# Two-way cross-attention block followed by a top-4 mixture-of-experts layer

A Trainium2 kernel in raw Bass, and a series of changes to it. Each change is traced through the code, then its result is given.

Stage A is a software pipeline over the batches: attention, residual, layer norm and router, with the middle rows stored to `mid_rows` and the routed rows scattered to `x_rows` by expert. Stage B runs over groups of 256 rows. The sync engine loads `xg`, the tensor engine transposes and multiplies, the scalar and vector engines evacuate high and low parts, and the gpsimd engine scatters `y_out` to `y_rows`. A final loop on the vector engine adds the four expert rows of each token, scaled by `share`, onto `z[b]`, and the scalar engine stores the sum. The stack-allocated `later` and `last` buffers share SBUF bytes, and hand-written semaphores order every engine and DMA.

## The inputs

The reference program's inputs, by name, type and shape:

~~~text
x: float32 [32, 256, 256]
ctx_1024: float32 [32, 256, 256]
L0_xattn_Wq1: float32 [256, 512]
L0_xattn_Wk1: float32 [256, 512]
L0_xattn_Wv1: float32 [256, 512]
L0_xattn_Wq2: float32 [256, 512]
L0_xattn_Wk2: float32 [256, 512]
L0_xattn_Wv2: float32 [256, 512]
L0_xattn_alpha_attn: float32 []
L0_xattn_Wout: float32 [512, 256]
L0_xattn_bout: float32 [256]
L0_ffn_gate_w: float32 [16, 256]
L0_ffn_w1: float32 [16, 256, 128]
L0_ffn_w3: float32 [16, 256, 128]
L0_ffn_w2: float32 [16, 128, 256]
~~~

## The kernel

This version passes the check below. Parts that the changes do not touch are left out, as marked.

~~~python
import math
from contextlib import ExitStack
import concourse.bass as bass
from concourse import mybir
F32 = mybir.dt.float32
F32R = mybir.dt.float32r
U32 = mybir.dt.uint32
I32 = mybir.dt.int32
BF16 = mybir.dt.bfloat16
ALU = mybir.AluOpType
ACT = mybir.ActivationFunctionType
AX = mybir.AxisListType
P = 128
TOP_K = 4
EPS = 1e-5
HEAD_DIM = 64
def wait_alone(eng, sem, count):
    eng.wait_ge(sem, count)
    eng.nop(nofuse=True)
def flat(ap):
    names = " ".join("abcd"[:len(ap.shape) - 1])
    return ap.rearrange(f"p {names} -> p ({names})")
def spread(ap, axis, shape):
    return ap.unsqueeze(axis).to_broadcast(shape)
def wait(eng, sem, count):
    if isinstance(count, int) and count <= 0:
        return
    eng.wait_ge(sem, count)
def xattn_moe_kernel(nc, x, ctx, Wq1, Wk1, Wv1, Wq2, Wk2, Wv2, alpha_attn, Wout, bout,
                     gate_w, w1, w3, w2, out):
    B, S, D = x.shape
    INNER = Wq1.shape[1]
    E, _, I = w1.shape
    KT = D // P
    ST = S // P
    PAIRS = INNER // P
    STEPS = 2 * PAIRS
    PROJS = 6 * INNER * KT // 512
    LOWS = PROJS * 2 // 3
    SCALE = HEAD_DIM ** -0.5
    TOKENS = B * S
    TT = TOKENS // P
    GROUP = 2 * P
    REGION = TOKENS + GROUP
    ROW = D + 4
    GROUPS = TOKENS * TOP_K // GROUP + E
    MOST = TOKENS // GROUP
    DUMP = TOKENS * TOP_K
    PIECE = KT * INNER
    LOADS = 8
    Z_AHEAD = 24
    TC = -(-GROUPS // P)
    assert S == 2 * P and D == 2 * P and INNER == 4 * P and I == P and B >= 4 and B % 4 == 0
    assert math.frexp(SCALE)[0] == 0.5
    assert GROUPS % LOADS == 0 and GROUPS >= 3 * LOADS
    ROUTER_STEPS = 20
    x_rows = nc.dram_tensor("x_rows", [E * REGION + E * GROUP, ROW], F32, kind="Internal").ap()
    y_rows = nc.dram_tensor("y_rows", [DUMP + 2 * E * GROUP, D], F32, kind="Internal").ap()
    mid_rows = nc.dram_tensor("mid_rows", [TOKENS, D], F32, kind="Internal").ap()
    group_table = nc.dram_tensor("group_table", [2, TC * P], I32, kind="Internal").ap()
    with ExitStack() as stack:
        def sb(name, shape, dt=F32, stack=stack):
            return stack.enter_context(nc.sbuf_tensor(name, shape, dt))
        def ps(name, shape, dt=F32, stack=stack):
            return stack.enter_context(nc.psum_tensor(name, shape, dt))
        def sem(name):
            return stack.enter_context(nc.semaphore(name))
        PROJ = [Wq2, Wk2, Wv2, Wk1, Wq1, Wv1]
# ... lines 69 to 88 left out
        with ExitStack() as a:
# ... lines 90 to 116 left out
            top = small("top", [P, ST, 8])
            topi = small("topi", [P, ST, 8], U32)
            topf = small("topf", [P, ST, TOP_K])
            tsum = small("tsum", [P, ST])
            trec = small("trec", [P, ST])
            onehot = small("onehot", [P, ST, TOP_K, E])
            chosen = small("chosen", [P, ST, E])
            chosen_b = small("chosen_b", [P, ST, E], BF16)
            place = small("place", [P, ST, E])
            slotf = small("slotf", [P, ST, TOP_K])
            slot_i = small("slot_i", [P, ST, TOP_K], I32)
        with ExitStack() as later:
            with ExitStack() as loading:
                late_slots = [sb(f"late_slot{i}", [P, PIECE], stack=loading)[:, :] for i in range(E // 2 + E // 4)]
            z_ahead = [sb(f"z_ahead{i}", [P, ST, D], stack=later) for i in range(Z_AHEAD)]
            wgu_lo = sb("wgu_lo", [P, E, KT, 2, I], F32R, later)
            wdn_lo = sb("wdn_lo", [P, E, D], F32R, later)
            wgu = [wgu_hi, wgu_lo]
            wdn = [wdn_hi, wdn_lo]
            xg = [sb(f"xg{i}", [P, 2, ROW], stack=later) for i in range(LOADS)]
            xgT = [[sb(f"xgT_hi{i}", [P, 2, KT, P], F32R, later), sb(f"xgT_lo{i}", [P, 2, KT, P], F32R, later)]
                   for i in range(2)]
            gated = [sb(f"gated{i}", [P, 2, I], stack=later) for i in range(2)]
            actT = [[sb(f"actT_hi{i}", [P, 2, P], F32R, later), sb(f"actT_lo{i}", [P, 2, P], F32R, later)]
                    for i in range(2)]
            y_out = [sb(f"y_out{i}", [P, 2, D], stack=later) for i in range(4)]
            plan = lambda name, shape, dt=F32: sb(name, shape, dt, later)
            count = plan("count", [P, E])
            over = plan("over", [P, E, MOST])
            ngroups = plan("ngroups", [P, E])
            trin = plan("trin", [P, E, E])
            ends = plan("ends", [P, E])
            past = plan("past", [P, TC, E])
            pastn = plan("pastn", [P, TC, E])
            texp = plan("texp", [P, TC])
            tstart = plan("tstart", [P, TC])
            trow = plan("trow", [P, TC])
            table = plan("table", [P, 2, TC], I32)
            base_i = plan("base_i", [P, E], I32)
        with ExitStack() as last:
            sb("z_held", [P, Z_AHEAD * ST * D], stack=last)
            y_in = [sb(f"y_in{i}", [P, ST, TOP_K, D], stack=last) for i in range(4)]
            z = z_ahead + [sb(f"z{b}", [P, ST, D], stack=last) for b in range(Z_AHEAD, B)]
        with ExitStack() as a:
            p_s = ps("p_s", [P, 4, 2 * S], stack=a)
            p_pt = ps("p_pt", [P, 2, 2 * S], stack=a)
            p_av = ps("p_av", [P, 2 * S], stack=a)
            p_x = ps("p_x", [P, 2 * S], stack=a)
        p_xt = ps("p_xt", [P, 2, 2, KT, P])
        p_gu = ps("p_gu", [P, 2, 2, 2 * I])
        p_at = ps("p_at", [P, 2, 512])
        p_y = ps("p_y", [P, 2, 2, D])
        sems = {}
        def new(*names):
            for n in names:
                sems[n] = sem(n)
            return [sems[n] for n in names] if len(names) > 1 else sems[names[0]]
        LATE_SLOTS = len(late_slots)
        early_in = [sem(f"early_in{i}") for i in range(4)]
        middle_in = [sem(f"middle_in{i}") for i in range(2)]
        late_in = [sem(f"late_in{i}") for i in range(LATE_SLOTS)]
        wout_in = new("wout_in")
        const_in, x_landed, ctx_landed, mid_stored, rows_sent, pads_sent = new(
            "const_in", "x_landed", "ctx_landed", "mid_stored", "rows_sent", "pads_sent")
        table_out, table_in = new("table_out", "table_in")
        xg_in = [sem(f"xg_in{i}") for i in range(LOADS)]
        y_sent = [sem(f"y_sent{i}") for i in range(4)]
        y_back = [sem(f"y_back{i}") for i in range(4)]
        z_back = sem("z_back")
        out_stored = sem("out_stored")
        consts_set, al_set, early_hi, early_lo, middle_hi, late_lo, gate_t, gate_hi, gate_lo = new(
            "consts_set", "al_set", "early_hi", "early_lo", "middle_hi", "late_lo", "gate_t", "gate_hi", "gate_lo")
        ctx_t, x_t, rowsT_hi, rowsT_lo, proj_done, proj_out = new(
            "ctx_t", "x_t", "rowsT_hi_set", "rowsT_lo_set", "proj_done", "proj_out")
        proj_lo = new("proj_lo")
        scores_done, nmx_set, exp_done, inv_set, normed_p = new(
            "scores_done", "nmx_set", "exp_done", "inv_set", "normed_p")
        pt_done, pt_out_a, pt_out_b, av_done, attn_out, outp_done, mid_set = new(
            "pt_done", "pt_out_a", "pt_out_b", "av_done", "attn_out", "outp_done", "mid_set")
        stats_set, mv_set, ve_set, rstd_set, ln1_set, ln2_set, x_res_set = new(
            "stats_set", "mv_set", "ve_set", "rstd_set", "ln1_set", "ln2_set", "x_res_set")
        moe_t, moeT_hi, moeT_lo, logits_done, logits_read, router_step, router_exp, places_done, copies_set = new(
# ... lines 199 to 211 left out
        def gate_up_source(e, slot):
            v = slot.rearrange("p (e k g i) -> p e k g i", e=2, k=KT, g=2)
            return [(v[:, :, :, g, :], w[e:e + 2].rearrange("e (k p) i -> p e k i", p=P))
                    for g, w in enumerate((w1, w3))]
        def down_source(e, slot):
            return [(slot.rearrange("p (e n) -> p e n", e=4), w2[e:e + 4].rearrange("e p n -> p e n"))]
        EARLY = len(PROJ)
        QUERIES = (0, 4)
        LOAD_ORDER = (0, 1, 4, 3, 5, 2)
# ... lines 221 to 233 left out
        MIDDLE = len(middle)
# ... lines 235 to 241 left out
        LATE = len(late)
        def arrived(pieces, slots, n):
            return 16 * sum(len(pieces[m][1]) for m in range(n % slots, n + 1, slots))
        def norm1(b):
            return 1 if isinstance(b, int) and b == 0 else 2 * b
        def norm2(b, cur):
            return 2 * b + 1 if cur else 2 * b
        N_CONST = 3
        EARLY_BEFORE = {0: (0, 1, 2), 3: (3,), 2: (4,), 8: (5,)}
        MIDDLE_BEFORE = {0: {9: 0, 10: 1, 1: 2, 4: 3}, 1: {3: 8, 8: 9, 9: 10, 1: 11}}
        MIDDLE_STEPS = {3: 4, 4: 5, 5: 6, 6: 7}
        assert EARLY == 6 and MIDDLE == 12 and STEPS == 8
        ORDER = (0, 3, 2, 8, 6, 9, 10, 11, 1, 7, 4, 5)
        LOW_ORDER = tuple(n for n in ORDER if n not in (4, 5, 10, 11))
        def nth(n):
            return ORDER.index(n) + 1
        def nth_low(n):
            return LOW_ORDER.index(n) + 1
        def nth_scores(u):
            return (2, 1)[u] if u < 2 else u + 1
        def proj_bank(n):
            if n < 6:
                return p_s[:, (0, 2, 1, 3, 0, 1)[n], :]
            return (p_x[:, :], p_s[:, 3, :], p_s[:, 2, :], p_pt[:, 0, :], p_av[:, :], p_pt[:, 1, :])[n - 6]
        block = stack.enter_context(nc.Block())
        def stage_a(eng, body):
            body(-1, True, False, False, False)
            body(0, True, True, False, False)
            body(1, True, True, True, False)
            with eng.Fori(2, B - 1) as b:
                body(b, True, True, True, True)
            body(B - 1, False, True, True, True)
            body(B, False, False, True, True)
            body(B + 1, False, False, False, True)
        def stage_b(eng, body, before=0, after=3):
            for j in range(-before, LOADS):
                body(j, j % LOADS)
            with eng.Fori(1, GROUPS // LOADS - 1) as q:
                for r in range(LOADS):
                    body(LOADS * q + r, r)
            for j in range(GROUPS - LOADS, GROUPS + after):
                body(j, j % LOADS)
        def exists(j):
            return not isinstance(j, int) or 0 <= j < GROUPS
        def pad(eng, row, n, groups):
            to = x_rows[bass.ds(row, groups * GROUP), :].rearrange("(n p) d -> p n d", p=P)
            eng.dma_start(to[:, :, 0:D], spread(bias[:, :], 1, [P, 2 * groups, D])).then_inc(pads_sent, 16)
            eng.dma_start(to[:, :, D:D + 1].bitcast(I32), flat(pad_target[:, n:n + groups, :]).unsqueeze(2),
                          allow_slow_non_contiguous=True).then_inc(pads_sent, 16)
        def pad_experts(eng, experts):
            for e in experts:
                row = eng.value_load(base_i[0:1, e:e + 1], min_val=e * REGION, max_val=e * REGION + TOKENS)
                pad(eng, row, e, 1)
        @block.sync
        def _(sp):
# ... lines 297 to 300 left out
            def load_piece(pieces, n, arrivals):
                for dst, src in pieces[n][1]:
                    sp.dma_start(dst, src).then_inc(arrivals[n % len(arrivals)], 16)
# ... lines 304 to 312 left out
            def iteration(b, load, store):
# ... lines 314 to 316 left out
                if store:
                    sp.wait_ge(mid_set, b)
                    sp.dma_start(mid_dram[b - 1], x_mid[:, :, :]).then_inc(mid_stored, 16)
                if load:
                    sp.wait_ge(ln1_set, b + 1)
# ... lines 322 to 340 left out
            pad_experts(sp, range(0, E, 2))
            sp.wait_ge(table_out, 16)
            sp.dma_start(table_row[:, :, :], group_table.rearrange("(a v) n -> a v n", a=1)).then_inc(table_in, 16)
            sp.wait_ge(rows_sent, 16 * ST * TOP_K * B)
            sp.wait_ge(pads_sent, 32 * (E + 1))
            sp.wait_ge(table_in, 16)
            def load_group(j, r):
                row = sp.value_load(table_row[0:1, 0, bass.ds(j, 1)], min_val=0, max_val=E * REGION + (E - 1) * GROUP)
                sp.dma_start(xg[r][:, :, 0:D + 1],
                             x_rows[bass.ds(row, GROUP), 0:D + 1].rearrange("(n p) d -> p n d", p=P)).then_inc(xg_in[r], 16)
            for r in range(LOADS):
                load_group(r, r)
            def next_group(q, r):
                wait_alone(sp, xg_t, LOADS * (q - 1) + r + 1)
                sp.wait_ge(y_sent[r % 4], 32 * (2 * q + r // 4 - 1))
                load_group(LOADS * q + r, r)
            def load_z(b, landed):
                sp.dma_start(z[b][:, :, :], mid_dram[b]).then_inc(landed, 16)
            sp.wait_ge(mid_stored, 16 * B)
            sp.wait_ge(late_lo, LATE)
            for q in range(1, Z_AHEAD // LOADS + 1):
                for r in range(LOADS):
                    next_group(q, r)
                    load_z(LOADS * (q - 1) + r, z_back)
            with sp.Fori(Z_AHEAD // LOADS + 1, GROUPS // LOADS) as q:
                for r in range(LOADS):
                    next_group(q, r)
            for i in range(4):
                sp.wait_ge(y_sent[i], 32 * (GROUPS // 4))
            for b in range(B):
                if b >= 4:
                    sp.wait_ge(z_step, ST * TOP_K * (b - 3))
                sp.dma_start(y_in[b % 4][:, :, :, :], y_dram[b]).then_inc(y_back[b % 4], 16)
                if b >= Z_AHEAD:
                    load_z(b, y_back[b % 4])
        @block.gpsimd
        def _(pool):
            for t in (ident, before, ones, routed):
                v = t[tuple([slice(None)] * len(t.shape))]
                pool.memset(v, 1.0 if t is ones or t is before else 0.0).then_inc(consts_set, 1)
            pool.wait_ge(consts_set, 4)
            pool.affine_select(out=ident[:, :], in_=ident[:, :], compare_op=ALU.not_equal, fill=1.0,
                               base=0, pattern=[[-1, P]], channel_multiplier=1).then_inc(consts_set, 1)
            pool.affine_select(out=before[:, :], in_=before[:, :], compare_op=ALU.is_gt, fill=0.0,
                               base=0, pattern=[[1, P]], channel_multiplier=-1).then_inc(consts_set, 1)
            pool.iota(pad_target[:, :, :], [[GROUP, 2 * E], [P, 2]], base=DUMP, channel_multiplier=1).then_inc(consts_set, 1)
            pool.memset(mhalf[:, :], -0.5).then_inc(consts_set, 1)
# ... lines 388 to 398 left out
            def rsqrt(n):
                pool.wait_ge(ve_set, n)
                pool.tensor_tensor(rstd[:, :], ve[:, :], mhalf[:, :], ALU.pow).then_inc(rstd_set, 1)
            def send(i):
                t, k = i // TOP_K, i % TOP_K
                pool.indirect_dma_start(x_rows, bass.IndirectOffsetOnAxis(ap=slot_i[:, t, k:k + 1], axis=0),
                                        routed[:, t, k, :], None).then_inc(rows_sent, 16)
            def normalise(b, u):
                pool.wait_ge(inv_set, STEPS * b + u + 1)
                pr, rc = probs[u % 2], inv[u % 2]
                for h, t in ((0, 0), (0, 1), (1, 0), (1, 1)):
                    g = 2 * h + t
                    pool.tensor_tensor(pr[:, h, t, :], pr[:, h, t, :], rc[:, g:g + 1].to_broadcast([P, S]),
                                       ALU.mult).then_inc(normed_p, 1)
            def iteration(b, nxt, cur, prev, old):
# ... lines 414 to 426 left out
                if cur:
                    wait(pool, mid_set, b)
                    pool.wait_ge(x_landed, 16 * (b + 1))
                    pool.tensor_tensor(x_res[:, :, :], x_in[:, :, :], spread(bias[:, :], 1, [P, ST, D]),
# ... lines 431 to 434 left out
            def return_group(j, r):
                if exists(j):
                    wait_alone(pool, y_set, j + 1)
                    for i in range(2):
                        pool.indirect_dma_start(
                            y_rows, bass.IndirectOffsetOnAxis(ap=xg[r][:, i, D:D + 1].bitcast(I32), axis=0),
                            y_out[r % 4][:, i, :], None).then_inc(y_sent[r % 4], 16)
            stage_b(pool, return_group, after=0)
        @block.scalar
        def _(act):
# ... lines 445 to 449 left out
            def early_piece(n):
                act.wait_ge(early_in[n % 4], arrived(early, 4, n))
                slot, _, hi, _, factor = early[n]
                act.activation(hi, slot, ACT.Copy, scale=factor).then_inc(early_hi, 1)
            def middle_piece(n):
                act.wait_ge(middle_in[n % 2], arrived(middle, 2, n))
                act.copy(middle[n][2], middle[n][0]).then_inc(middle_hi, 1)
            def value_evac(b, n, d):
                await_bank(b, n)
                act.activation(val[d][:, n % 2, :], proj_bank(n), ACT.Copy,
                               scale=alphas[:, d:d + 1]).then_inc(proj_out, 1)
            def proj_evac(b, n, dst):
                await_bank(b, n)
                act.copy(dst, proj_bank(n)).then_inc(proj_out, 1)
            def await_bank(b, n):
                if isinstance(b, int) and b == 0:
                    for m in EARLY_BEFORE.get(n, ()):
                        early_piece(m)
                if isinstance(b, int) and n in MIDDLE_BEFORE.get(b, ()):
                    middle_piece(MIDDLE_BEFORE[b][n])
                act.wait_ge(proj_done, PROJS * b + nth(n))
            def probsT_out(b, u):
                act.wait_ge(pt_done, 2 * (STEPS * b + u) + 1)
                wait(act, av_done, STEPS * b + u)
                act.copy(flat(probsT[:, 0, :, :]), p_pt[:, 0, :]).then_inc(pt_out_a, 1)
            def attn_evac(b, p):
                act.wait_ge(av_done, STEPS * b + 2 * p + 2)
                act.copy(attnT[:, p, :], p_av[:, 0:S]).then_inc(attn_out, 1)
            def exps(b, u):
                act.wait_ge(nmx_set, STEPS * b + u + 1)
                wait(act, pt_done, 2 * (STEPS * b + u - 1))
                wait(act, inv_set, STEPS * b + u - 1)
                for g in range(4):
                    h, t = g // 2, g % 2
                    act.activation(probs[u % 2][:, h, t, :], p_s[:, 2 * (u % 2) + h, t * S:(t + 1) * S], ACT.Exp,
                                   bias=nmx[u % 2][:, g:g + 1],
                                   accum_out=sums[u % 2][:, g:g + 1]).then_inc(exp_done, 1)
            def iteration(b, nxt, cur, prev, old):
# ... lines 488 to 513 left out
                if prev:
                    act.wait_ge(moe_t, pb + 1)
                    wait(act, logits_done, pb)
                    act.copy(flat(moeT[0][:, :, :]), p_pt[:, 1, :]).then_inc(moeT_hi, 1)
                if cur:
# ... lines 519 to 543 left out
                if prev:
                    act.wait_ge(logits_read, pb + 1)
                    wait(act, router_step, ROUTER_STEPS * pb)
                    act.activation(pexp[:, :, :], lexp[:, :, :], ACT.Exp).then_inc(router_exp, 1)
                if cur:
                    probsT_out(b, 5)
                    exps(b, 7)
            def middle_step(b, u):
                if isinstance(b, int) and b == 0:
                    middle_piece(MIDDLE_STEPS[u])
            def context_hi(b):
                act.wait_ge(ctx_t, b + 1)
                act.copy(flat(rowsT[0][0][:, :, :]), p_x[:, :]).then_inc(rowsT_hi, 1)
            def copies(m, t):
                act.wait_ge(ln2_set, m + 1)
                ins = act.copy(routed[:, t, 1:TOP_K, 0:D], spread(routed[:, t, 0, 0:D], 1, [P, TOP_K - 1, D]))
                if t == ST - 1:
                    ins.then_inc(copies_set, 1)
            stage_a(act, iteration)
            act.wait_ge(plan_step, 15)
            pad_experts(act, range(1, E, 2))
            def group(j, r):
                if exists(j - 1):
                    i = (r + 1) % 2
                    act.wait_ge(gu_done, j)
                    wait(act, act_t, j - 2)
                    act.activation(gated[i][:, :, :], p_gu[:, i, :, 0:I], ACT.Tanh, scale=0.5).then_inc(tanh_done, 1)
                if exists(j - 2):
                    i = r % 2
                    act.wait_ge(act_t, j - 1)
                    wait(act, down_done, j - 3)
                    act.copy(flat(actT[i][0][:, :, :]), p_at[:, i, 0:2 * P]).then_inc(actT_hi, 1)
                if exists(j - 3):
                    i, o = (r + 1) % 2, (r + 1) % 4
                    act.wait_ge(down_done, j - 2)
                    wait(act, y_sent[o], 8 * (j - 3 - o))
                    act.copy(flat(y_out[o][:, :, :]), flat(p_y[:, i, :, :])).then_inc(y_set, 1)
                if exists(j + 1):
                    i = (r + 1) % 2
                    act.wait_ge(xg_t, j + 2)
                    wait(act, gu_done, j)
                    act.copy(flat(xgT[i][0][:, :, :, :]), flat(p_xt[:, i, :, :, :])).then_inc(xgT_hi, 1)
            stage_b(act, group, before=1, after=3)
            for b in range(B):
                act.wait_ge(z_step, ST * TOP_K * (b + 1))
                act.dma_start(out_dram[b], z[b][:, :, :]).then_inc(out_stored, 16)
            act.wait_ge(out_stored, 16 * B)
        @block.vector
        def _(dve):
            dve.wait_ge(al_set, 1)
            dve.tensor_scalar(alphas[:, 0:1], al[:, 1:2], 0.5, 0.5, ALU.mult, ALU.add).then_inc(al_set, 1)
            dve.tensor_scalar(alphas[:, 1:2], al[:, 1:2], -0.5, 0.5, ALU.mult, ALU.add).then_inc(al_set, 1)
            dve.wait_ge(gate_hi, 1)
            dve.tensor_tensor(wgate[:, :, 1, :], p_x[:, 0:KT * E].rearrange("p (k e) -> p k e", k=KT),
                              wgate[:, :, 0, :].bitcast(F32), ALU.subtract).then_inc(gate_lo, 1)
            dve.wait_ge(consts_set, 15)
            def probsT_out(b, u):
                dve.wait_ge(pt_done, 2 * (STEPS * b + u) + 2)
                wait(dve, av_done, STEPS * b + u)
                dve.tensor_copy(flat(probsT[:, 1, :, :]), p_pt[:, 1, :]).then_inc(pt_out_b, 1)
            def norm_stats(n, src):
                for t in range(ST):
                    last = dve.bn_stats(stats[:, t, :], src[:, t, :])
                last.then_inc(stats_set, 1)
                wait_alone(dve, stats_set, n)
                for t in range(ST):
                    last = dve.bn_aggr(mv[:, t, :], stats[:, t, :])
                last.then_inc(mv_set, 1)
                dve.wait_ge(mv_set, n)
                dve.tensor_scalar(ve[:, :], mv[:, :, 1], EPS, None, ALU.add).then_inc(ve_set, 1)
            def norm_apply(n, src, dst, done):
                dve.wait_ge(rstd_set, n)
                for t in range(ST):
                    last = dve.tensor_scalar(dst(t), src[:, t, :], mv[:, t, 0:1], rstd[:, t:t + 1],
                                             ALU.subtract, ALU.mult)
                last.then_inc(done, 1)
            def read_logits(m):
                step = ROUTER_STEPS * m
                parts = p_x[:, 0:2 * ST * E].rearrange("p (t a e) -> p t e a", t=ST, a=2)
                dve.wait_ge(logits_done, m + 1)
                dve.tensor_reduce(lsum[:, :, :], parts, AX.X, ALU.add).then_inc(router_step, 1)
                dve.wait_ge(router_step, step + 1)
                dve.tensor_reduce(lmax[:, :], lsum[:, :, :], AX.X, ALU.max).then_inc(router_step, 1)
                dve.wait_ge(router_step, step + 2)
                dve.tensor_tensor(lexp[:, :, :], lsum[:, :, :], spread(lmax[:, :], 2, [P, ST, E]),
                                  ALU.subtract).then_inc(logits_read, 1)
            def router_top(m):
                step = ROUTER_STEPS * m
                wait_alone(dve, router_exp, m + 1)
                for t in range(ST):
                    dve.max(top[:, t, :], pexp[:, t, :]).then_inc(router_step, 1)
                dve.wait_ge(router_step, step + 4)
                dve.tensor_reduce(tsum[:, :], top[:, :, 0:TOP_K], AX.X, ALU.add).then_inc(router_step, 1)
                for t in range(ST):
                    dve.max_index(topi[:, t, :], top[:, t, :], pexp[:, t, :]).then_inc(router_step, 1)
            def router_onehot(m):
                step = ROUTER_STEPS * m
                TE = [P, ST, TOP_K, E]
                dve.wait_ge(router_step, step + 7)
                dve.tensor_copy(topf[:, :, :], topi[:, :, 0:TOP_K]).then_inc(router_step, 1)
                dve.reciprocal(trec[:, :], tsum[:, :]).then_inc(router_step, 1)
                dve.wait_ge(router_step, step + 9)
# ... lines 646 to 650 left out
            def router_chosen(m):
                step = ROUTER_STEPS * m
                dve.wait_ge(router_step, step + 11)
                dve.tensor_reduce(chosen[:, :, :], onehot[:, :, :, :].rearrange("p t k e -> p t e k"), AX.X,
                                  ALU.add).then_inc(router_step, 1)
                dve.wait_ge(router_step, step + 12)
                dve.tensor_copy(chosen_b[:, :, :], chosen[:, :, :]).then_inc(router_step, 1)
            def route(m):
                step = ROUTER_STEPS * m
                TE = [P, ST, TOP_K, E]
# ... lines 661 to 675 left out
            def row_max(b, u):
                dve.wait_ge(scores_done, STEPS * b + nth_scores(u))
                i = u % 2
                wait(dve, exp_done, 4 * (STEPS * b + u - 1))
                dve.tensor_reduce(nmx[i][:, :], p_s[:, 2 * i:2 * i + 2, :].rearrange("p h (t k) -> p (h t) k", t=ST),
                                  AX.X, ALU.max, negate=True).then_inc(nmx_set, 1)
            def normalise(b, u):
                i = u % 2
                dve.wait_ge(exp_done, 4 * (STEPS * b + u + 1))
                wait(dve, normed_p, 4 * (STEPS * b + u - 1))
                dve.reciprocal(inv[i][:, :], sums[i][:, :]).then_inc(inv_set, 1)
            def context_lo(b):
                dve.wait_ge(rowsT_hi, 2 * b + 1)
                dve.tensor_tensor(flat(rowsT[0][1][:, :, :]), p_x[:, :],
                                  flat(rowsT[0][0][:, :, :]).bitcast(F32), ALU.subtract).then_inc(rowsT_lo, 1)
            def proj_rest(b, n, dst):
                if isinstance(b, int) and b == 0:
                    for m in EARLY_BEFORE.get(n, ()):
                        dve.wait_ge(early_hi, m + 1)
                        slot, _, hi, lo, factor = early[m]
                        dve.scalar_tensor_tensor(lo, slot, factor, hi.bitcast(F32),
                                                 ALU.mult, ALU.subtract).then_inc(early_lo, 1)
                dve.wait_ge(proj_out, PROJS * b + nth(n))
                dve.tensor_tensor(flat(dst[1]), proj_bank(n), flat(dst[0]).bitcast(F32), ALU.subtract).then_inc(proj_lo, 1)
            def half(parts, i):
                return [t[:, 2 * i:2 * i + 2, :] for t in parts]
            def iteration(b, nxt, cur, prev, old):
# ... lines 703 to 716 left out
                if cur:
                    dve.wait_ge(rowsT_hi, 2 * b + 2)
                    dve.tensor_tensor(flat(rowsT[1][1][:, :, :]), p_av[:, :],
                                      flat(rowsT[1][0][:, :, :]).bitcast(F32), ALU.subtract).then_inc(rowsT_lo, 1)
                if old:
                    route(b - 2)
# ... lines 723 to 733 left out
                if prev:
                    dve.wait_ge(outp_done, pb + 1)
                    dve.wait_ge(x_res_set, pb + 1)
                    wait(dve, mid_stored, 16 * pb)
                    dve.tensor_tensor(flat(x_mid[:, :, :]), p_x[:, :], flat(x_res[:, :, :]),
                                      ALU.add).then_inc(mid_set, 1)
# ... lines 740 to 746 left out
                if prev:
                    wait(dve, rows_sent, 16 * ST * TOP_K * pb)
                    norm_apply(norm2(b, cur), x_mid, lambda t: routed[:, t, 0, 0:D], ln2_set)
                if cur:
                    proj_rest(b, 1, half(qT[0], 1))
                    proj_rest(b, 7, half(kT[0], 1))
                if prev:
                    dve.wait_ge(moeT_hi, pb + 1)
                    dve.tensor_tensor(flat(moeT[1][:, :, :]), p_pt[:, 1, :],
                                      flat(moeT[0][:, :, :]).bitcast(F32), ALU.subtract).then_inc(moeT_lo, 1)
                if nxt:
                    dve.wait_ge(x_landed, 16 * (b + 2))
# ... lines 759 to 778 left out
            def planned(ins):
                n_steps[0] += 1
                ins.then_inc(plan_step, 1)
                dve.wait_ge(plan_step, n_steps[0])
            TE = [P, TC, E]
# ... lines 784 to 794 left out
            planned(dve.tensor_reduce(tstart[:, :], pastn[:, :, :], AX.X, ALU.add))
            planned(dve.tensor_tensor(tstart[:, :], group_no[:, :], tstart[:, :], ALU.subtract))
            planned(dve.tensor_scalar(trow[:, :], texp[:, :], float(REGION), None, ALU.mult))
            planned(dve.tensor_copy(base_i[:, :], base[:, :]))
            planned(dve.scalar_tensor_tensor(trow[:, :], tstart[:, :], float(GROUP), trow[:, :], ALU.mult, ALU.add))
            dve.tensor_scalar(table[:, 1, :], texp[:, :], float(E - 1), None, ALU.min)
            planned(dve.tensor_copy(table[:, 0, :], trow[:, :]))
            for n in range(LATE):
                dve.wait_ge(late_in[n], arrived(late, LATE_SLOTS, n))
                slot, _, hi, lo = late[n]
                dve.tensor_tensor(lo, slot, hi.bitcast(F32), ALU.subtract).then_inc(late_lo, 1)
            def group(j, r):
                if exists(j - 1):
                    i = (r + 1) % 2
                    dve.wait_ge(tanh_done, j)
                    dve.scalar_tensor_tensor(gated[i][:, :, :], gated[i][:, :, :], 1.0, p_gu[:, i, :, 0:I],
                                             ALU.add, ALU.mult).then_inc(gate_step, 1)
                    dve.wait_ge(gate_step, j)
                    dve.tensor_tensor(gated[i][:, :, :], p_gu[:, i, :, I:2 * I], gated[i][:, :, :],
                                      ALU.mult).then_inc(act_set, 1)
                if exists(j - 2):
                    i = r % 2
                    dve.wait_ge(actT_hi, j - 1)
                    wait(dve, down_done, j - 3)
                    dve.tensor_tensor(flat(actT[i][1][:, :, :]), p_at[:, i, 0:2 * P],
                                      flat(actT[i][0][:, :, :]).bitcast(F32), ALU.subtract).then_inc(actT_lo, 1)
                if exists(j + 1):
                    i = (r + 1) % 2
                    dve.wait_ge(xgT_hi, j + 2)
                    wait(dve, gu_done, j)
                    dve.tensor_tensor(flat(xgT[i][1][:, :, :, :]), flat(p_xt[:, i, :, :, :]),
                                      flat(xgT[i][0][:, :, :, :]).bitcast(F32), ALU.subtract).then_inc(xgT_lo, 1)
            stage_b(dve, group, before=1, after=2)
            for b in range(B):
                dve.wait_ge(y_back[b % 4], 16 * (b // 4 + 1 + max(0, (b - Z_AHEAD) // 4 + 1)))
                if b == 0:
                    dve.wait_ge(z_back, 16 * Z_AHEAD)
                for k in range(TOP_K):
                    for t in range(ST):
                        if k:
                            dve.wait_ge(z_step, ST * TOP_K * b + ST * k + t - 1)
                        dve.scalar_tensor_tensor(z[b][:, t, :], y_in[b % 4][:, t, k, :],
                                                 share[:, ST * b + t, k:k + 1], z[b][:, t, :],
                                                 ALU.mult, ALU.add).then_inc(z_step, 1)
        @block.tensor
        def _(pe):
            pe.wait_ge(consts_set, 15)
            pe.wait_ge(const_in, 16 * N_CONST)
            for k in range(KT):
                last = pe.transpose(p_x[:, k * E:(k + 1) * E], gate_rows[:, k * P:(k + 1) * P], ident[0:E, 0:E])
            last.then_inc(gate_t, 1)
            PASSES = ((0, 0), (0, 1), (1, 0))
            def transpose_rows(dst, src):
                for k in range(KT):
                    for t in range(ST):
                        mm = pe.transpose(dst[:, k * S + t * P:k * S + (t + 1) * P],
                                          src(t)[:, k * P:(k + 1) * P], ident[:, :])
                return mm
# ... lines 853 to 862 left out
            def project_rows(n, w, t):
                i = 0
                for k in range(KT):
                    for r, a in PASSES:
                        mm = pe.matmul(proj_bank(n), rowsT[w // 3][r][:, k, t * P:(t + 1) * P], wp[a][:, w, k, :],
                                       start=(i == 0), stop=(i == 5))
                        i += 1
                mm.then_inc(proj_done, 1)
            def project(b, n):
# ... lines 872 to 875 left out
                if n == 0:
                    wait(pe, exp_done, 4 * (STEPS * b - 1))
                elif n == 3:
                    wait(pe, exp_done, 4 * STEPS * b)
                elif n == 6:
                    if not isinstance(b, int) or b >= 2:
                        pe.wait_ge(router_step, ROUTER_STEPS * (b - 2) + 15)
                elif n == 9:
                    wait(pe, pt_out_a, STEPS * b)
                elif n == 10:
                    wait(pe, attn_out, PAIRS * b)
                elif n == 11:
                    wait(pe, pt_out_b, STEPS * b)
                elif n == 1:
                    pe.wait_ge(exp_done, 4 * (STEPS * b + 2))
# ... lines 891 to 951 left out
            def context_t(b):
                pe.wait_ge(ctx_landed, 16 * (b + 1))
                if isinstance(b, int) and b == 0:
                    pe.wait_ge(gate_lo, 1)
                elif isinstance(b, int) and b == 1:
                    pe.wait_ge(proj_lo, nth_low(6))
                else:
                    pe.wait_ge(mid_set, b - 1)
                transpose_rows(p_x, lambda t: rows[:, t, :]).then_inc(ctx_t, 1)
            def rows_t(b):
                pe.wait_ge(ln1_set, b + 1)
                wait(pe, attn_out, PAIRS * b - 1)
                transpose_rows(p_av, lambda t: rows[:, t, :]).then_inc(x_t, 1)
            def moe_rows_t(m, cur):
                pe.wait_ge(ln2_set, m + 1)
                pe.wait_ge(pt_out_b, STEPS * (m + 1) + (1 if cur else 0))
                transpose_rows(p_pt[:, 1, :], lambda t: routed[:, t, 0, 0:D]).then_inc(moe_t, 1)
# ... lines 969 to 993 left out
            def places(m):
                pe.wait_ge(router_step, ROUTER_STEPS * m + 13)
                pe.matmul(p_x[:, 64:64 + E], before[:, :], chosen_b[:, 0, :], start=True, stop=True)
                pe.matmul(p_x[:, 64 + E:64 + 2 * E], before[:, :], chosen_b[:, 1, :], start=True, stop=False)
                pe.matmul(p_x[:, 64 + E:64 + 2 * E], ones[:, :], chosen_b[:, 0, :], start=False, stop=True)
                pe.matmul(p_x[:, 96:96 + E], ones[:, :], chosen_b[:, 0, :], start=True, stop=False)
                pe.matmul(p_x[:, 96:96 + E], ones[:, :], chosen_b[:, 1, :], start=False,
                          stop=True).then_inc(places_done, 1)
# ... lines 1002 to 1064 left out
            pe.wait_ge(middle_hi, MIDDLE)
            pe.wait_ge(late_lo, LATE)
            def expert_of(j):
                return pe.value_load(table_row[0:1, 1, bass.ds(j, 1)], min_val=0, max_val=E - 1)
            experts = {}
            def group(j, r):
                if exists(j - 2) and r < 2:
                    experts[(r - 2) % LOADS] = expert_of(j - 2)
                if exists(j + 1):
                    i = (r + 1) % 2
                    pe.wait_ge(xg_in[(r + 1) % LOADS], xg_loads(j + 1, r + 1))
                    wait(pe, xgT_lo, j)
                    for n in range(2):
                        for k in range(KT):
                            mm = pe.transpose(p_xt[:, i, n, k, :], xg[(r + 1) % LOADS][:, n, k * P:(k + 1) * P], ident[:, :])
                    mm.then_inc(xg_t, 1)
                if exists(j):
                    i = r % 2
                    experts[r] = expert_of(j)
                    pe.wait_ge(xgT_lo, j + 1)
                    wait(pe, act_set, j - 1)
                    for n in range(2):
                        m = 0
                        for k in range(KT):
                            for h, a in PASSES:
                                mm = pe.matmul(p_gu[:, i, n, :], xgT[i][h][:, n, k, :],
                                               wgu[a][:, bass.ds(experts[r], 1), k, :, :].rearrange("p e g i -> p (e g i)"),
                                               start=(m == 0), stop=(m == 5))
                                m += 1
                    mm.then_inc(gu_done, 1)
                if exists(j - 1):
                    i = (r + 1) % 2
                    pe.wait_ge(act_set, j)
                    wait(pe, actT_lo, j - 2)
                    for n in range(2):
                        mm = pe.transpose(p_at[:, i, n * P:(n + 1) * P], gated[i][:, n, :], ident[:, :])
                    mm.then_inc(act_t, 1)
                if exists(j - 2):
                    i = r % 2
                    pe.wait_ge(actT_lo, j - 1)
                    wait(pe, y_set, j - 3)
                    for n in range(2):
                        for m, (h, a) in enumerate(PASSES):
                            mm = pe.matmul(p_y[:, i, n, :], actT[i][h][:, n, :],
                                           wdn[a][:, bass.ds(experts[(r - 2) % LOADS], 1), :].rearrange("p e d -> p (e d)"),
                                           start=(m == 0), stop=(m == 2))
                    mm.then_inc(down_done, 1)
            def xg_loads(j, r):
                return 16 // LOADS * (j - r % LOADS) + 16
            stage_b(pe, group, before=1, after=2)
_INS = ['x', 'ctx_1024', 'L0_xattn_Wq1', 'L0_xattn_Wk1', 'L0_xattn_Wv1', 'L0_xattn_Wq2', 'L0_xattn_Wk2',
        'L0_xattn_Wv2', 'L0_xattn_alpha_attn', 'L0_xattn_Wout', 'L0_xattn_bout', 'L0_ffn_gate_w', 'L0_ffn_w1',
        'L0_ffn_w3', 'L0_ffn_w2']
def kernel(**inputs):
# ... lines 1119 to 1124 left out
    for name in _INS:
        a = _np.ascontiguousarray(inputs[name])
        arrays[f"in_{name}_dram"] = a
        args.append(nc.dram_tensor(f"in_{name}_dram", a.shape, _mybir.dt.from_np(a.dtype), kind="ExternalInput").ap())
    shape = _np.shape(inputs["x"])
    args.append(nc.dram_tensor("out_0_dram", shape, _mybir.dt.float32, kind="ExternalOutput").ap())
# ... lines 1131 to 1134 left out
~~~

## The check

Each version is built for the chip and then run in the instruction-level simulator with its race detector on. The run must end, and the outputs must be finite and agree with the reference within bounds. A version can fail by a data race (a PSUM bank conflict among them), a semaphore race, a deadlock, NaN or inf, wrong values, a read of memory that it has not written, or a refusal by the build. The simulator fills memory that was never written with NaN and refuses most reads of bytes that still belong to an earlier tile.

## Change 1, to the kernel above

~~~diff
--- before.py
+++ after.py
@@ -126,9 +126,7 @@
             slotf = small("slotf", [P, ST, TOP_K])
             slot_i = small("slot_i", [P, ST, TOP_K], I32)
         with ExitStack() as later:
-            with ExitStack() as loading:
-                late_slots = [sb(f"late_slot{i}", [P, PIECE], stack=loading)[:, :] for i in range(E // 2 + E // 4)]
-            z_ahead = [sb(f"z_ahead{i}", [P, ST, D], stack=later) for i in range(Z_AHEAD)]
+            late_slots = [sb(f"late_slot{i}", [P, PIECE], stack=later)[:, :] for i in range(E // 2 + E // 4)]
             wgu_lo = sb("wgu_lo", [P, E, KT, 2, I], F32R, later)
             wdn_lo = sb("wdn_lo", [P, E, D], F32R, later)
             wgu = [wgu_hi, wgu_lo]
@@ -154,9 +152,8 @@
             table = plan("table", [P, 2, TC], I32)
             base_i = plan("base_i", [P, E], I32)
         with ExitStack() as last:
-            sb("z_held", [P, Z_AHEAD * ST * D], stack=last)
             y_in = [sb(f"y_in{i}", [P, ST, TOP_K, D], stack=last) for i in range(4)]
-            z = z_ahead + [sb(f"z{b}", [P, ST, D], stack=last) for b in range(Z_AHEAD, B)]
+            z = [sb(f"z{i}", [P, ST, D], stack=last) for i in range(4)]
         with ExitStack() as a:
             p_s = ps("p_s", [P, 4, 2 * S], stack=a)
             p_pt = ps("p_pt", [P, 2, 2 * S], stack=a)
@@ -182,8 +179,7 @@
         xg_in = [sem(f"xg_in{i}") for i in range(LOADS)]
         y_sent = [sem(f"y_sent{i}") for i in range(4)]
         y_back = [sem(f"y_back{i}") for i in range(4)]
-        z_back = sem("z_back")
-        out_stored = sem("out_stored")
+        out_stored = [sem(f"out_stored{i}") for i in range(4)]
         consts_set, al_set, early_hi, early_lo, middle_hi, late_lo, gate_t, gate_hi, gate_lo = new(
             "consts_set", "al_set", "early_hi", "early_lo", "middle_hi", "late_lo", "gate_t", "gate_hi", "gate_lo")
         ctx_t, x_t, rowsT_hi, rowsT_lo, proj_done, proj_out = new(
@@ -350,29 +346,23 @@
                              x_rows[bass.ds(row, GROUP), 0:D + 1].rearrange("(n p) d -> p n d", p=P)).then_inc(xg_in[r], 16)
             for r in range(LOADS):
                 load_group(r, r)
-            def next_group(q, r):
-                wait_alone(sp, xg_t, LOADS * (q - 1) + r + 1)
-                sp.wait_ge(y_sent[r % 4], 32 * (2 * q + r // 4 - 1))
-                load_group(LOADS * q + r, r)
-            def load_z(b, landed):
-                sp.dma_start(z[b][:, :, :], mid_dram[b]).then_inc(landed, 16)
-            sp.wait_ge(mid_stored, 16 * B)
-            sp.wait_ge(late_lo, LATE)
-            for q in range(1, Z_AHEAD // LOADS + 1):
+            with sp.Fori(1, GROUPS // LOADS) as q:
                 for r in range(LOADS):
-                    next_group(q, r)
-                    load_z(LOADS * (q - 1) + r, z_back)
-            with sp.Fori(Z_AHEAD // LOADS + 1, GROUPS // LOADS) as q:
-                for r in range(LOADS):
-                    next_group(q, r)
+                    wait_alone(sp, xg_t, LOADS * (q - 1) + r + 1)
+                    sp.wait_ge(y_sent[r % 4], 32 * (2 * q + r // 4 - 1))
+                    load_group(LOADS * q + r, r)
             for i in range(4):
                 sp.wait_ge(y_sent[i], 32 * (GROUPS // 4))
-            for b in range(B):
-                if b >= 4:
-                    sp.wait_ge(z_step, ST * TOP_K * (b - 3))
-                sp.dma_start(y_in[b % 4][:, :, :, :], y_dram[b]).then_inc(y_back[b % 4], 16)
-                if b >= Z_AHEAD:
-                    load_z(b, y_back[b % 4])
+            sp.wait_ge(mid_stored, 16 * B)
+            for r in range(4):
+                sp.dma_start(y_in[r][:, :, :, :], y_dram[r]).then_inc(y_back[r], 16)
+                sp.dma_start(z[r][:, :, :], mid_dram[r]).then_inc(y_back[r], 16)
+            if B > 4:
+                with sp.Fori(1, B // 4) as q:
+                    for r in range(4):
+                        sp.wait_ge(out_stored[r], 16 * q)
+                        sp.dma_start(y_in[r][:, :, :, :], y_dram[4 * q + r]).then_inc(y_back[r], 16)
+                        sp.dma_start(z[r][:, :, :], mid_dram[4 * q + r]).then_inc(y_back[r], 16)
         @block.gpsimd
         def _(pool):
             for t in (ident, before, ones, routed):
@@ -584,10 +574,16 @@
                     wait(act, gu_done, j)
                     act.copy(flat(xgT[i][0][:, :, :, :]), flat(p_xt[:, i, :, :, :])).then_inc(xgT_hi, 1)
             stage_b(act, group, before=1, after=3)
-            for b in range(B):
-                act.wait_ge(z_step, ST * TOP_K * (b + 1))
-                act.dma_start(out_dram[b], z[b][:, :, :]).then_inc(out_stored, 16)
-            act.wait_ge(out_stored, 16 * B)
+            for r in range(4):
+                act.wait_ge(z_step, ST * TOP_K * (r + 1))
+                act.dma_start(out_dram[r], z[r][:, :, :]).then_inc(out_stored[r], 16)
+            if B > 4:
+                with act.Fori(1, B // 4) as q:
+                    for r in range(4):
+                        act.wait_ge(z_step, ST * TOP_K * (4 * q + r + 1))
+                        act.dma_start(out_dram[4 * q + r], z[r][:, :, :]).then_inc(out_stored[r], 16)
+            for r in range(4):
+                act.wait_ge(out_stored[r], 16 * (B // 4))
         @block.vector
         def _(dve):
             dve.wait_ge(al_set, 1)
@@ -825,17 +821,21 @@
                     dve.tensor_tensor(flat(xgT[i][1][:, :, :, :]), flat(p_xt[:, i, :, :, :]),
                                       flat(xgT[i][0][:, :, :, :]).bitcast(F32), ALU.subtract).then_inc(xgT_lo, 1)
             stage_b(dve, group, before=1, after=2)
-            for b in range(B):
-                dve.wait_ge(y_back[b % 4], 16 * (b // 4 + 1 + max(0, (b - Z_AHEAD) // 4 + 1)))
-                if b == 0:
-                    dve.wait_ge(z_back, 16 * Z_AHEAD)
+            def total(b, r, loads):
+                dve.wait_ge(y_back[r], loads)
                 for k in range(TOP_K):
                     for t in range(ST):
                         if k:
                             dve.wait_ge(z_step, ST * TOP_K * b + ST * k + t - 1)
-                        dve.scalar_tensor_tensor(z[b][:, t, :], y_in[b % 4][:, t, k, :],
-                                                 share[:, ST * b + t, k:k + 1], z[b][:, t, :],
+                        dve.scalar_tensor_tensor(z[r][:, t, :], y_in[r][:, t, k, :],
+                                                 share[:, bass.ds(ST * b + t, 1), k], z[r][:, t, :],
                                                  ALU.mult, ALU.add).then_inc(z_step, 1)
+            for r in range(4):
+                total(r, r, 32)
+            if B > 4:
+                with dve.Fori(1, B // 4) as q:
+                    for r in range(4):
+                        total(4 * q + r, r, 32 * (q + 1))
         @block.tensor
         def _(pe):
             pe.wait_ge(consts_set, 15)
~~~

The change replaces the early per-batch loads into `z_ahead` with a four-slot ring of `z` and `y_in` loaded after the expert groups, rolls the final loops, and splits `out_stored` by slot. Two things are to be checked: whether every access to the `later` buffers has ended before `y_in` and `z` land over them, and whether `out_stored[r]` at `16 * q` covers every earlier use of `y_in[r]` and `z[r]`.

The `last` stack holds four `y_in` tiles of 8 KiB and four `z` tiles of 2 KiB per partition, at the bytes where `later` starts with `late_slots`. Before the first of these loads the sync engine waits for `y_sent[i]` at `32 * (GROUPS // 4)`: two return DMAs of 16 for every group. Each return follows `y_set`, which follows `down_done`, and the tensor engine awaits `late_lo` at `LATE` ahead of its first group. The matmuls, the evacuations feeding them, and the reads of `xg`, `y_out` and `late_slots` have therefore ended. The planning tiles are used earlier still: the vector engine's plan precedes its `stage_b`, and the sync engine awaits `table_out` and `pads_sent` ahead of its first group load.

A batch adds `ST * TOP_K`, or 8, to `z_step`. Store `4 * q + r` waits for all of its batch's 8, so its completion follows every read of `y_in[r]` and every write of `z[r]`. The reload in round `q` waits for `out_stored[r]` at `16 * q`, which needs all `q` earlier stores of that slot. Its two loads bring `y_back[r]` to exactly `32 * (q + 1)`, and no further load of that slot is issued before this batch's own store lands. Both places hold.

Verdict: it passes the check.

Result: the version passed the check.

## Change 2, to the kernel above

~~~diff
--- before.py
+++ after.py
@@ -354,14 +354,14 @@
                 wait_alone(sp, xg_t, LOADS * (q - 1) + r + 1)
                 sp.wait_ge(y_sent[r % 4], 32 * (2 * q + r // 4 - 1))
                 load_group(LOADS * q + r, r)
-            def load_z(b, landed):
-                sp.dma_start(z[b][:, :, :], mid_dram[b]).then_inc(landed, 16)
+            def load_z(b):
+                sp.dma_start(z[b][:, :, :], mid_dram[b]).then_inc(z_back, 16)
             sp.wait_ge(mid_stored, 16 * B)
             sp.wait_ge(late_lo, LATE)
             for q in range(1, Z_AHEAD // LOADS + 1):
                 for r in range(LOADS):
                     next_group(q, r)
-                    load_z(LOADS * (q - 1) + r, z_back)
+                    load_z(LOADS * (q - 1) + r)
             with sp.Fori(Z_AHEAD // LOADS + 1, GROUPS // LOADS) as q:
                 for r in range(LOADS):
                     next_group(q, r)
@@ -372,7 +372,7 @@
                     sp.wait_ge(z_step, ST * TOP_K * (b - 3))
                 sp.dma_start(y_in[b % 4][:, :, :, :], y_dram[b]).then_inc(y_back[b % 4], 16)
                 if b >= Z_AHEAD:
-                    load_z(b, y_back[b % 4])
+                    load_z(b)
         @block.gpsimd
         def _(pool):
             for t in (ident, before, ones, routed):
~~~

The change makes `load_z` always increment `z_back`, including for batches from `Z_AHEAD` on, whose loads formerly incremented `y_back[b % 4]`, and leaves the vector engine's waits as they were. Two things are to be checked: whether each count awaited on `y_back[b % 4]` equals what its remaining loads deliver, and whether some wait orders the load of `z[b]` from `Z_AHEAD` on before its first use.

Take `B` above 24, so that batches from `Z_AHEAD` on exist. `y_back[0]` is now incremented only by `y_in` loads, 16 for each of batches 0, 4, 8, 12, 16, 20 and 24. That is 112 once the load of batch 24 has landed. The vector engine's wait for `b` = 24 is unchanged: `16 * (b // 4 + 1 + max(0, (b - Z_AHEAD) // 4 + 1))` is 16 * (6 + 1 + 1), or 128.

The next increment of that slot, if `B` reaches past 28, comes from batch 28. The sync engine issues it behind `sp.wait_ge(z_step, ST * TOP_K * (b - 3))`, which is 8 * 25 = 200. Batches 0 to 23 leave `z_step` at 192, and the missing eight are batch 24's own adds, parked behind the 128. The scalar engine's store of batch 24 waits for the same 200. With `B` equal to 28 no further load exists at all.

The second place is also open: `z_back` is awaited only when `b == 0`, at 384, so nothing orders the load of `z[24]` before its use. The vector engine never reaches that use, because it stops at the `y_back` wait first.

Verdict: it deadlocks.

Result: the version deadlocked.

~~~text
DeadlockException: Deadlock detected!
simulate(): machine quiescent with 17 timeline(s) still parked — deadlock:
  core 0 I-1141: parked on SemWait { wait: SyncWait { sync_type: semaphore, id: 202, ant_name: Some("z_step"), wait_mode: sem_ge_imm, wait_value: Some(200), wait_reg: None }, receive_overhead_ns: 0 }
  core 0 I-2894: parked on SemWait { wait: SyncWait { sync_type: semaphore, id: 202, ant_name: Some("z_step"), wait_mode: sem_ge_imm, wait_value: Some(200), wait_reg: None }, receive_overhead_ns: 4 }
  core 0 I-4415: parked on SemWait { wait: SyncWait { sync_type: semaphore, id: 139, ant_name: Some("y_back0"), wait_mode: sem_ge_imm, wait_value: Some(128), wait_reg: None }, receive_overhead_ns: 7 }
[cut]
~~~

## Change 3, to the kernel above

~~~diff
--- before.py
+++ after.py
@@ -354,14 +354,14 @@
                 wait_alone(sp, xg_t, LOADS * (q - 1) + r + 1)
                 sp.wait_ge(y_sent[r % 4], 32 * (2 * q + r // 4 - 1))
                 load_group(LOADS * q + r, r)
-            def load_z(b, landed):
-                sp.dma_start(z[b][:, :, :], mid_dram[b]).then_inc(landed, 16)
+            def load_z(b):
+                sp.dma_start(z[b][:, :, :], mid_dram[b]).then_inc(z_back, 16)
             sp.wait_ge(mid_stored, 16 * B)
             sp.wait_ge(late_lo, LATE)
             for q in range(1, Z_AHEAD // LOADS + 1):
                 for r in range(LOADS):
                     next_group(q, r)
-                    load_z(LOADS * (q - 1) + r, z_back)
+                    load_z(LOADS * (q - 1) + r)
             with sp.Fori(Z_AHEAD // LOADS + 1, GROUPS // LOADS) as q:
                 for r in range(LOADS):
                     next_group(q, r)
@@ -372,7 +372,7 @@
                     sp.wait_ge(z_step, ST * TOP_K * (b - 3))
                 sp.dma_start(y_in[b % 4][:, :, :, :], y_dram[b]).then_inc(y_back[b % 4], 16)
                 if b >= Z_AHEAD:
-                    load_z(b, y_back[b % 4])
+                    load_z(b)
         @block.gpsimd
         def _(pool):
             for t in (ident, before, ones, routed):
@@ -826,9 +826,8 @@
                                       flat(xgT[i][0][:, :, :, :]).bitcast(F32), ALU.subtract).then_inc(xgT_lo, 1)
             stage_b(dve, group, before=1, after=2)
             for b in range(B):
-                dve.wait_ge(y_back[b % 4], 16 * (b // 4 + 1 + max(0, (b - Z_AHEAD) // 4 + 1)))
-                if b == 0:
-                    dve.wait_ge(z_back, 16 * Z_AHEAD)
+                dve.wait_ge(y_back[b % 4], 16 * (b // 4 + 1))
+                dve.wait_ge(z_back, 16 * max(b + 1, Z_AHEAD))
                 for k in range(TOP_K):
                     for t in range(ST):
                         if k:
~~~

The change counts every load of `z` on `z_back`, and has the vector engine wait per batch for `y_back[b % 4]` and for `z_back` at `16 * max(b + 1, Z_AHEAD)`. Two things are to be checked: whether `y_back[b % 4]` at `16 * (b // 4 + 1)` proves that `y_in[b % 4]` has landed, and whether `z_back` at its awaited count proves that `z[b]` has landed with other loads in flight.

`y_back[b % 4]` is incremented by the `y_in` loads alone, one load of 16 per four batches, so batch `b` brings its slot to `16 * (b // 4 + 1)`. The load of batch `b + 4` into that slot waits for `z_step` at `ST * TOP_K * (b + 1)`, which needs batch `b` summed. One load per slot is in flight, and the count proves that `y_in[b % 4]` has landed.

`z_back` reaches 384 with the 24 early loads. Where `B` is above 24, load 24 is issued at `z_step` 168, load 25 at 176, load 26 at 184 and load 27 at 192. The vector engine reaches 192 after batch 23 and then asks for `16 * max(b + 1, Z_AHEAD)` = 400 for `b` = 24. No line makes loads 25 to 27 wait for load 24 to land, so all four may be in flight on `z_back`, bringing up to 64 increments.

The Trainium skill's page "DMA: Bandwidth & Descriptors" says that engines finish independently and that a later DMA's completions can fill an earlier one's count. Sixteen increments from any mix pass the wait, so `z[24]` can be read before its bytes arrive.

Verdict: it fails with a semaphore race.

Result: the version failed with a semaphore race.

~~~text
SemaphoreRace: DVE (I-4439) waits for semaphore $143 z_back >= 400, which can be met by SP (I-1130) (incremented it to 400) and also by SP (I-1139) (incremented it to 448): on hardware the wait may pass after either.
~~~

## Change 4, to the kernel above

~~~diff
--- before.py
+++ after.py
@@ -826,9 +826,8 @@
                                       flat(xgT[i][0][:, :, :, :]).bitcast(F32), ALU.subtract).then_inc(xgT_lo, 1)
             stage_b(dve, group, before=1, after=2)
             for b in range(B):
-                dve.wait_ge(y_back[b % 4], 16 * (b // 4 + 1 + max(0, (b - Z_AHEAD) // 4 + 1)))
-                if b == 0:
-                    dve.wait_ge(z_back, 16 * Z_AHEAD)
+                dve.wait_ge(y_back[b % 4], 16 * (b // 4 + 1))
+                dve.wait_ge(z_back, 16 * max(b + 1, Z_AHEAD))
                 for k in range(TOP_K):
                     for t in range(ST):
                         if k:
~~~

The change has the vector engine wait per batch for `y_back[b % 4]` at `16 * (b // 4 + 1)` and `z_back` at `16 * max(b + 1, Z_AHEAD)`, leaving the loads and their increments untouched. Two things are to be checked: whether `y_back[b % 4]` at that count proves that `y_in[b % 4]` has landed, and whether the increments made to `z_back` reach every count awaited on it.

For `b >= Z_AHEAD` the sync engine still issues two DMAs that increment `y_back[b % 4]`: the `y_in` load, then `load_z(b, y_back[b % 4])`. Batches 0, 4, 8, 12, 16 and 20 leave `y_back[0]` at 96. For batch 24 the `y_in[0]` load carries it to 112 and the `z[24]` load to 128, and no wait stands between the two issues.

The vector engine now asks at `b` = 24 for `16 * (b // 4 + 1)`, which is 112. Both DMAs can be in flight, with 32 increments of which any 16 suffice. By the Trainium skill's page "DMA: Bandwidth & Descriptors", only the full count shows that the data landed. The wait can pass on increments of the `z[24]` load while part of `y_in[0]` is still missing, so the count does not prove the landing.

`z_back` carries a second fault. Its increments come only from the 24 early loads and stop at 384, while `16 * max(b + 1, Z_AHEAD)` asks for 400 at `b` = 24, so a chip would hang on that line. The `y_back` wait stands one line earlier, and the ambiguous count is met there first.

Verdict: it fails with a semaphore race.

Result: the version failed with a semaphore race.

~~~text
SemaphoreRace: DVE (I-4438) waits for semaphore $139 y_back0 >= 112, which can be met by SP (I-1129) (incremented it to 112) and also by SP (I-1130) (incremented it to 128): on hardware the wait may pass after either.
~~~
